# A change to a kernel

A Trainium2 kernel in raw Bass. Each change is traced through the code before it is run; then its result is given, and at the end why.

## The inputs

From the reference program:

~~~python
kernel_name = 'mk_prb_d1_jaxref_r8_8176f8'
_drawn_inputs = setup_inputs
def setup_inputs(seed: int=0):
    np.random.seed(seed)
    _w = jnp.asarray
    def _L0_attn_setup():
        import jax, jax.numpy as jnp
        import numpy as np
        B, S, D, H, DH = (4, 256, 128, 16, 64)
        SCALE = 1.0 / DH ** 0.5
        LN_EPS = 1e-05
        def _layer_norm(x, gamma, beta):
            mu = jnp.mean(x, axis=-1, keepdims=True)
            var = jnp.mean(jnp.square(x - mu), axis=-1, keepdims=True)
            return gamma * (x - mu) * jax.lax.rsqrt(var + LN_EPS) + beta
        key = jax.random.key(seed)
        ks = jax.random.split(key, 5)
        h = jax.random.normal(ks[0], (B, S, D), dtype=jnp.float32)
        Wq = SCALE * jax.random.normal(ks[1], (D, H * DH), dtype=jnp.float32)
        Wk = SCALE * jax.random.normal(ks[2], (D, H * DH), dtype=jnp.float32)
        Wv = SCALE * jax.random.normal(ks[3], (D, H * DH), dtype=jnp.float32)
        Wo = SCALE * jax.random.normal(ks[4], (H * DH, D), dtype=jnp.float32)
        gamma = jnp.ones((D,), dtype=jnp.float32)
        beta = jnp.zeros((D,), dtype=jnp.float32)
        return {'h': h, 'Wq': Wq, 'Wk': Wk, 'Wv': Wv, 'Wo': Wo, 'gamma': gamma, 'beta': beta}
    _L0_attn_in = _L0_attn_setup()
    def _L0_ffn_setup():
        import jax, jax.numpy as jnp
        import numpy as np
        D_MODEL, D_FF, N_EXPERTS, TOP_K = (128, 256, 8, 2)
        B, S = (2, 256)
        key = jax.random.key(seed)
        ks = jax.random.split(key, 6)
        sd = 1.0 / np.sqrt(D_MODEL)
        sf = 1.0 / np.sqrt(D_FF)
        return {'x': jax.random.normal(ks[0], (B, S, D_MODEL), jnp.float32), 'router_w': jax.random.normal(ks[1], (N_EXPERTS, D_MODEL), jnp.float32) * sd, 'gate_w': jax.random.normal(ks[2], (N_EXPERTS, D_MODEL, D_FF), jnp.float32) * sd, 'gate_b': jnp.zeros((N_EXPERTS, D_FF), jnp.float32), 'up_w': jax.random.normal(ks[3], (N_EXPERTS, D_MODEL, D_FF), jnp.float32) * sd, 'up_b': jnp.zeros((N_EXPERTS, D_FF), jnp.float32), 'down_w': jax.random.normal(ks[4], (N_EXPERTS, D_FF, D_MODEL), jnp.float32) * sf, 'down_b': jnp.zeros((N_EXPERTS, D_MODEL), jnp.float32)}
    _L0_ffn_in = _L0_ffn_setup()
    _d = {'L0_attn_h': _L0_attn_in['h'], 'L0_attn_Wq': _L0_attn_in['Wq'], 'L0_attn_Wk': _L0_attn_in['Wk'], 'L0_attn_Wv': _L0_attn_in['Wv'], 'L0_attn_Wo': _L0_attn_in['Wo'], 'L0_attn_gamma': _L0_attn_in['gamma'], 'L0_attn_beta': _L0_attn_in['beta'], 'L0_ffn_router_w': _L0_ffn_in['router_w'], 'L0_ffn_gate_w': _L0_ffn_in['gate_w'], 'L0_ffn_gate_b': _L0_ffn_in['gate_b'], 'L0_ffn_up_w': _L0_ffn_in['up_w'], 'L0_ffn_up_b': _L0_ffn_in['up_b'], 'L0_ffn_down_w': _L0_ffn_in['down_w'], 'L0_ffn_down_b': _L0_ffn_in['down_b']}
    _x0 = _d['L0_attn_h']
    _d['L0_attn_h'] = jax.random.normal(jax.random.fold_in(jax.random.key(seed), 1), (4, 512, 128), dtype=_x0.dtype)
    del _x0
    return _d
def setup_inputs(seed=0):
    import zlib
    import numpy as np
    out = dict(_drawn_inputs(seed))
    spreads = {'L0_attn_gamma': (1.0, 0.2),
     'L0_attn_beta': (0.0, 0.1),
     'L0_ffn_gate_b': (0.0, 0.339),
     'L0_ffn_up_b': (0.0, 0.336),
     'L0_ffn_down_b': (0.0, 0.1)}
    factors = {}
    for name, (base, spread) in spreads.items():
        noise = np.random.default_rng([zlib.crc32(name.encode()), seed]).standard_normal(out[name].shape)
        drawn = base * np.exp(spread * noise) if base else spread * noise
        out[name] = jnp.asarray(drawn.astype(out[name].dtype))
    for name, factor in factors.items():
        out[name] = (out[name] * factor).astype(out[name].dtype)
    return out
~~~

## The kernel

This version passes the check below. Parts that the changes do not touch are left out, as marked.

~~~python
from contextlib import ExitStack
import concourse.bass as bass
from concourse import mybir
ALU = mybir.AluOpType
ACT = mybir.ActivationFunctionType
AX = mybir.AxisListType
F32 = mybir.dt.float32
F32R = mybir.dt.float32r
P = 128
B, S, D = 4, 512, 128
T = B * S
NT = T // P
TB = S // P
DH = 64
NP = 8
E = 8
F = 256
NF = F // P
EPS = 1e-5
SCALE = DH ** -0.5
def layer_kernel(nc: bass.Bass, x, wq, wk, wv, wo, gamma, beta, router_w,
# ... lines 22 to 24 left out
    with ExitStack() as ctx:
        def sb(name, shape, dt=F32):
            return ctx.enter_context(nc.sbuf_tensor(name, shape, dt))
        def sem(name):
            return ctx.enter_context(nc.semaphore(name))
        ident = sb("ident", [P, P])
        ones = sb("ones", [P, P])
        ones_r = sb("ones_r", [P, P], F32R)
        pick = sb("pick", [P, TB])
        rest = sb("rest", [P, NT, D])
        xn = sb("xn", [P, NT, D])
        xt_hi = sb("xt_hi", [P, T], F32R)
        xt_lo = sb("xt_lo", [P, T], F32R)
        gb = sb("gb", [P, 2, D])
        prob = sb("prob", [P, NT, E])
        above = sb("above", [P, NT, E, E])[:, :, :, :]
        rank = sb("rank", [P, NT, E])[:, :, :]
        biast = sb("biast", [P, 2, E * NF])
        bias_now = sb("bias_now", [P, 2, 2, NF])
        down_bias = sb("down_bias", [E, D])
        small = sb("small", [P, 8, NT])
        stats = sb("stats", [P, NT, 6])
        mv = sb("mv", [P, NT, 2])
        stats2 = sb("stats2", [P, NT, 6])
        mv2 = sb("mv2", [P, NT, 2])
        rows = sb("rows", [P, 2, D])
        grow = sb("grow", [1, 2, D])
        rw_hi = sb("rw_hi", [P, E], F32R)
        rw_lo = sb("rw_lo", [P, E], F32R)
        wqk_hi = sb("wqk_hi", [P, 2, NP * P], F32R)
        wqk_lo = sb("wqk_lo", [P, 2, NP * P], F32R)
        wv_hi = sb("wv_hi", [P, NP * P], F32R)
        wv_lo = sb("wv_lo", [P, NP * P], F32R)
        wo_sb = sb("wo_sb", [P, NP, D])
        v_now = sb("v_now", [P, TB, NP * P])
# ... lines 60 to 64 left out
        q_top = sb("q_top", [P, 2, P])
# ... lines 66 to 75 left out
        wd = [sb(f"wd{i}", [P, NF, D])[:, :, :] for i in range(2)]
        hid = [sb(f"hid{i}", [P, NF, S])[:, :, :] for i in range(2)]
        gated = [sb(f"gated{c}", [P, S])[:, :] for c in range(NF)]
        probt = sb("probt", [E, S])[:, :]
        raw = probs[:, 1, :, :, :].rearrange("p k h s -> p (k h s)")
        wqk = raw[:, 0:2 * NP * P].rearrange("p (a n) -> p a n", a=2)
        wv_in = raw[:, 2 * NP * P:3 * NP * P]
        bias_rows, router_rows = rows[0:2 * E * NF, 0, :], rows[0:E, 1, :]
        psum = ctx.enter_context(nc.psum_tensor("psum", [P, 8, 512], F32))
        sc_bank, mx_bank = 0, 4
        v_bank = k_bank = 6
        q_bank = 7
        o_psum = psum[:, 6, :]
# ... lines 89 to 94 stand in the diff
        rows_loaded = sem("rows_loaded")
        wqk_loaded = sem("wqk_loaded")
        wo_loaded = sem("wo_loaded")
        const_made = sem("const_made")
        pick_made = sem("pick_made")
        wv_rounded = sem("wv_rounded")
        wv_split = sem("wv_split")
        wqk_rounded = sem("wqk_rounded")
        w_split = sem("w_split")
# ... lines 104 to 109 stand in the diff
        xt_hi_ready = sem("xt_hi_ready")
        xt_lo_ready = sem("xt_lo_ready")
        rows_turned = sem("rows_turned")
        rows_kept = sem("rows_kept")
        logits_ready = sem("logits_ready")
        logits_kept = sem("logits_kept")
        v_ready = sem("v_ready")
        v_kept = sem("v_kept")
# ... lines 118 to 128 left out
        top_scores = sem("top_scores")
        top_ready = sem("top_ready")
# ... lines 131 to 160 left out
        UNITS = NP * B
        LAST = UNITS - 1
        def slice_of(u):
            if u == 0:
                return None
            b, j = (u - 1) // NP, (u - 1) % NP
            if j < TB:
                return (TB * b + j, 1) if b else None
            return (TB * (b + 1) + j - TB, 0) if b + 1 < B else None
        def slices_before(u):
# ... lines 171 to 177 stand in the diff
        @block.tensor
        def _(pe):
            def turn(b, bank):
                for k in range(TB):
                    pe.wait_ge(xn_ready, TB * b + k + 1)
                    mm = pe.transpose(psum[:, bank, P * k:P * k + P], xn[:, TB * b + k, :], ident[:, :])
                mm.then_inc(xt_turned, 1)
# ... lines 185 to 194 stand in the diff
                cols, tok = slice(512 * half, 512 * half + 512), slice(P * t, P * t + P)
                o = psum[:, bank, :]
                pe.matmul(o, xt_hi[:, tok], wv_hi[:, cols], start=True, stop=False)
                pe.matmul(o, xt_hi[:, tok], wv_lo[:, cols], start=False, stop=False)
                pe.matmul(o, xt_lo[:, tok], wv_hi[:, cols], start=False, stop=True).then_inc(v_ready, 1)
            def route_logits(b, bank):
                pe.wait_ge(xt_lo_ready, b + 1)
                for t in range(TB * b, TB * b + TB):
                    at = E * (t % TB)
                    o, tok = psum[:, bank, at:at + E], slice(P * t, P * t + P)
                    pe.matmul(o, xt_hi[:, tok], rw_hi[:, :], start=True, stop=False)
                    pe.matmul(o, xt_hi[:, tok], rw_lo[:, :], start=False, stop=False)
                    mm = pe.matmul(o, xt_lo[:, tok], rw_hi[:, :], start=False, stop=True)
                mm.then_inc(logits_ready, 1)
            def project(u):
                b, pair = u // NP, u % NP
                tok, cols = slice(S * b, S * b + S), slice(P * pair, P * pair + P)
                if pair == 0:
                    pe.wait_ge(xt_lo_ready, b + 1)
# ... lines 214 to 217 left out
                for which, bank in ((1, k_bank), (0, q_bank)):
                    o = psum[:, bank, :]
# ... lines 220 to 226 left out
            def scores_for_max(u, qt):
# ... lines 228 to 232 left out
                for h in range(2):
                    of = slice(DH * h, DH * h + DH)
                    mm = pe.matmul(psum[:, mx_bank + h, :], q_hi[of, par, P * qt:P * qt + P], k_hi[of, par, :],
                                   start=True, stop=True)
                mm.then_inc(top_scores, 1)
            def turn_max(u):
                pe.wait_ge(top_ready, 4 * u + 4)
                pe.transpose(turned, q_top[:, u % 2, :], ident[:, :]).then_inc(top_turned, 1)
            def scores(u, kt):
                par, keys = u % 2, slice(P * kt, P * kt + P)
                for n, (of_k, of_q) in enumerate(((k_hi, q_hi), (k_lo, q_hi), (k_hi, q_lo))):
                    for h in range(2):
                        of = slice(DH * h, DH * h + DH)
                        pe.matmul(psum[:, sc_bank + 2 * (kt % 2) + h, :], of_k[of, par, keys], of_q[of, par, :],
                                  start=(n == 0), stop=False)
            def scores_shift(u, kt):
                for h in range(2):
                    of = slice(DH * h, DH * h + DH)
                    mm = pe.matmul(psum[:, sc_bank + 2 * (kt % 2) + h, :], ones_r[of, :], shift[of, u % 2, :],
                                   start=False, stop=True)
                mm.then_inc(scores_ready, 1)
            def values(u, kt):
                pair, par = u % NP, u % 2
                for h in range(2):
                    at = P * pair + DH * h
                    mm = pe.matmul(o_psum[DH * h:DH * h + DH, :], v_now[:, kt, at:at + DH],
                                   probs[:, par, kt, h, :], start=(kt == 0), stop=(kt == TB - 1))
                if kt == TB - 1:
                    mm.then_inc(pv_done, 1)
            def denominators(u):
# ... lines 263 to 265 left out
                for h in range(2):
                    mm = pe.matmul(den_psum[DH * h:DH * h + DH, :], ones[:, 0:DH], psums[:, u % 2, h, :],
                                   start=True, stop=True)
                mm.then_inc(den_ready, 1)
            def last_denominators():
                pe.wait_ge(part_sums, 2 * LAST + 1)
                pe.wait_ge(inv_ready, 2 * LAST)
                for h in range(2):
                    parts = (psums[:, LAST % 2, h, :], probs[:, LAST % 2, 2, h, :], probs[:, LAST % 2, 3, h, :])
                    for i, part in enumerate(parts):
                        mm = pe.matmul(den_psum[DH * h:DH * h + DH, :], ones[:, 0:DH], part,
                                       start=(i == 0), stop=(i == len(parts) - 1))
                mm.then_inc(den_ready, 1)
            def output_share(u):
                pe.wait_ge(o_ready, u + 1)
                bank = share_bank(u)
                for t in range(TB):
                    mm = pe.matmul(psum[:, bank, P * t:P * t + P], o_norm[:, P * t:P * t + P],
                                   wo_sb[:, u % NP, :], start=True, stop=True)
                mm.then_inc(wo_ready, 1)
            def unit(u):
                more = u + 1 < UNITS
                pe.wait_ge(lo_ready, 2 * u + 2)
                pe.wait_ge(*((probs_ready, 4 * u - 1) if u else (v_kept, 2 * TB)))
                scores(u, 0)
                if u:
                    pe.wait_ge(probs_ready, 4 * u)
                scores(u, 1)
# ... lines 294 to 303 stand in the diff
                if slice_of(u):
                    project_v(*slice_of(u), v_bank)
                if more:
                    pe.wait_ge(lo_ready, 2 * u + 4)
                if u >= 2:
                    output_share(u - 2)
                if more:
                    scores_for_max(u + 1, 1)
                if u >= 1:
                    pe.wait_ge(v_kept, max(slices_before(u + 1), v_needed(u - 1)))
# ... lines 314 to 322 left out
                scores_shift(u, 2)
                pe.wait_ge(probs_ready, 4 * u + 2)
                scores(u, 3)
                scores_shift(u, 3)
                if more:
                    scores_for_max(u + 1, 3)
                if u + 2 < UNITS:
# ... lines 330 to 339 stand in the diff
                for k in range(TB):
                    mm = pe.transpose(psum[0:E, probt_bank, P * k:P * k + P], prob[:, TB * b + k, :], ident[:, :])
                mm.then_inc(probt_turned, 1)
            def routed_bias(b):
                pe.wait_ge(probt_kept, b + 1)
                if b:
                    pe.wait_ge(bias_kept, b)
                for k in range(TB):
                    mm = pe.matmul(psum[:, probt_bank + 1, P * k:P * k + P], probt[:, P * k:P * k + P],
                                   down_bias[:, :], start=True, stop=True)
                mm.then_inc(bias_ready, 1)
            def gate_up(e, par, blk, c, first):
                step = 8 * e + 2 * blk + c
                if not (first and blk == 0):
                    pe.wait_ge(hid_ready, step - 1)
                tok, f = slice(S * blk, S * blk + S), slice(P * c, P * c + P)
                for which in range(2):
                    o = psum[:, gate_bank + 2 * c + which, :]
                    pe.matmul(o, w_hi[par][:, which, f], xt_hi[:, tok], start=True, stop=False)
                    pe.matmul(o, w_lo[par][:, which, f], xt_hi[:, tok], start=False, stop=False)
                    mm = pe.matmul(o, w_hi[par][:, which, f], xt_lo[:, tok], start=False, stop=True)
                mm.then_inc(gate_ready, 1)
            def down(e, par, blk, first):
# ... lines 363 to 366 left out
                for t in range(TB):
                    for c in range(NF):
                        mm = pe.matmul(psum[:, down_bank + blk % 2, P * t:P * t + P],
                                       hid[blk % 2][:, c, P * t:P * t + P], wd[par][:, c, :],
                                       start=(c == 0), stop=(c == NF - 1))
                mm.then_inc(down_ready, 1)
            def expert(e, par, first):
                pe.wait_ge(w_parted, 2 * e + 2)
                for blk in range(B):
                    for c in range(NF):
                        gate_up(e, par, blk, c, first)
                    if blk:
                        down(e, par, blk - 1, first)
# ... lines 380 to 401 stand in the diff
            for u in range(UNITS):
                unit(u)
            pe.wait_ge(o_copied, LAST)
            pe.wait_ge(probs_ready, 4 * LAST + 4)
            for kt in range(TB):
                values(LAST, kt)
            last_denominators()
# ... lines 409 to 418 left out
            for blk in range(2, B):
                for c in range(NF):
# ... lines 421 to 426 left out
            for blk in range(B):
                for c in range(NF):
                    gate_up(1, 1, blk, c, False)
                turn_prob(blk)
                down(*((1, 1, blk - 1) if blk else (0, 0, B - 1)), False)
                routed_bias(blk)
            with pe.Fori(1, E // 2) as twice:
                for par in range(2):
                    expert(2 * twice + par, par, False)
# ... lines 436 to 441 stand in the diff
            def copy_xt(b, bank):
                act.wait_ge(xt_turned, b + 1)
                act.activation(xt_hi[:, S * b:S * b + S], psum[:, bank, :], ACT.Copy).then_inc(xt_hi_ready, 1)
            def keep_v(n, t, half, bank):
                act.wait_ge(v_ready, n + 1)
                act.activation(v_now[:, t % TB, 512 * half:512 * half + 512], psum[:, bank, :], ACT.Copy)\
                   .then_inc(v_kept, 1)
            def keep_logits(b, bank):
                act.wait_ge(logits_ready, b + 1)
                act.activation(prob[:, TB * b:TB * b + TB, :].rearrange("p t e -> p (t e)"),
                               psum[:, bank, 0:TB * E], ACT.Copy).then_inc(logits_kept, 1)
            def upper(u):
                par = u % 2
                act.wait_ge(qk_ready, 2 * u + 1)
                act.activation(k_hi[:, par, :], psum[:, k_bank, :], ACT.Copy).then_inc(hi_ready, 1)
                act.wait_ge(qk_ready, 2 * u + 2)
                act.activation(q_hi[:, par, :], psum[:, q_bank, :], ACT.Copy).then_inc(hi_ready, 1)
# ... lines 459 to 461 left out
            def guess_inverse(u):
                act.wait_ge(den_ready, u + 1)
                act.activation(guess[:, :], den_psum, ACT.Ln).then_inc(log_ready, 1)
                act.wait_ge(log_ready, u + 1)
                act.activation(guess[:, :], guess[:, :], ACT.Exp, scale=-1.0).then_inc(guess_ready, 1)
            def copy_share(u):
# ... lines 468 to 470 left out
                act.activation(share[:, :], psum[:, share_bank(u), :], ACT.Copy).then_inc(share_copied, 1)
            def exponent(u, kt):
                act.wait_ge(scores_ready, 4 * u + kt + 1)
                bank = sc_bank + 2 * (kt % 2)
                act.activation(probs[:, u % 2, kt, :, :], psum[:, bank:bank + 2, :], ACT.Exp, scale=SCALE)\
                   .then_inc(probs_ready, 1)
            def unit(u):
                if u >= 2:
                    act.wait_ge(sums_ready, u - 1)
                if u == LAST:
                    act.wait_ge(shifted, 1)
                    act.activation(prob[:, :, :], prob[:, :, :], ACT.Exp).then_inc(exp_ready, 1)
# ... lines 483 to 485 left out
                if slice_of(u):
                    keep_v(slices_before(u), *slice_of(u), v_bank)
                exponent(u, 1)
                if u >= 2:
                    copy_share(u - 2)
                if u >= 1:
                    copy_output(u - 1)
                    guess_inverse(u - 1)
                exponent(u, 2)
# ... lines 495 to 504 stand in the diff
                if not (isinstance(e, int) and e == 0 and blk == 0):
                    act.wait_ge(hid_ready, step - 1)
                act.activation(gated[c], psum[:, gate_bank + 2 * c, :], ACT.Silu,
                               bias=bias_now[:, par, 0, c:c + 1]).then_inc(silu_ready, 1)
            def expert(e, par):
                act.wait_ge(bias_set, e + 1)
                for blk in range(B):
# ... lines 512 to 536 stand in the diff
                unit(u)
            copy_output(LAST)
            guess_inverse(LAST)
            copy_share(LAST - 1)
            act.wait_ge(bias_set, 1)
            for blk in range(B):
                for c in range(NF):
# ... lines 544 to 547 left out
            for blk in range(B):
                for c in range(NF):
# ... lines 550 to 553 left out
                act.activation(probt, psum[0:E, probt_bank, :], ACT.Copy).then_inc(probt_kept, 1)
                if blk == 2:
                    act.wait_ge(base_var, 1)
                    act.activation(small[:, 1, :], small[:, 0, :], ACT.Sqrt).then_inc(base_root, 1)
            with act.Fori(1, E // 2) as twice:
# ... lines 559 to 561 left out
        def _(dve):
            step = 0
            def variances(b):
                nonlocal step
                dve.wait_ge(x_loaded[b], 16)
                for t in range(TB * b, TB * b + TB):
                    dve.bn_stats(stats[:, t, :], rest[:, t, :]).then_inc(stat_step, 1)
                step += TB
                dve.wait_ge(stat_step, step)
                for t in range(TB * b, TB * b + TB):
                    dve.bn_aggr(mv[:, t, :], stats[:, t, :]).then_inc(stat_step, 1)
                step += TB
                dve.wait_ge(stat_step, step)
                g = slice(TB * b, TB * b + TB)
                dve.tensor_scalar(small[:, 0, g], mv[:, g, 1], EPS, None, ALU.add).then_inc(var_ready, 1)
# ... lines 577 to 600 stand in the diff
                dve.tensor_reduce(small[:, 4, :], prob[:, :, :], AX.X, ALU.max).then_inc(route_step, 1)
                dve.wait_ge(route_step, 1)
                top = small[:, 4, :].unsqueeze(2).to_broadcast([P, NT, E])
                dve.tensor_tensor(prob[:, :, :], prob[:, :, :], top, ALU.subtract).then_inc(shifted, 1)
            inv = small[:, 6, :].unsqueeze(2).to_broadcast([P, NT, E])
            def route_softmax():
                dve.wait_ge(exp_ready, 1)
                dve.tensor_reduce(small[:, 5, :], prob[:, :, :], AX.X, ALU.add).then_inc(route_step, 1)
                dve.wait_ge(route_step, 2)
                dve.reciprocal(small[:, 6, :], small[:, 5, :]).then_inc(route_step, 1)
                dve.wait_ge(route_step, 3)
                dve.tensor_tensor(prob[:, :, :], prob[:, :, :], inv, ALU.mult).then_inc(route_step, 1)
            def route_compare():
                dve.wait_ge(route_step, 4)
                for k in range(E):
                    for lo, hi, op in ((0, k + 1, ALU.is_gt), (k + 1, E, ALU.is_ge)):
                        if hi > lo:
                            other = prob[:, :, k:k + 1].to_broadcast([P, NT, hi - lo])
                            dve.tensor_tensor(above[:, :, lo:hi, k], other, prob[:, :, lo:hi], op)\
                               .then_inc(route_step, 1)
            compared = 4 + 2 * E - 1
            def route_rank():
                dve.wait_ge(route_step, compared)
                dve.tensor_reduce(rank, above, AX.X, ALU.add).then_inc(route_step, 1)
            def route_weights():
                dve.wait_ge(route_step, compared + 1)
                dve.scalar_tensor_tensor(out=prob[:, :, :], in0=rank, scalar=2.0, in1=prob[:, :, :],
                                         op0=ALU.is_lt, op1=ALU.mult).then_inc(route_step, 1)
                dve.wait_ge(route_step, compared + 2)
                dve.tensor_reduce(small[:, 5, :], prob[:, :, :], AX.X, ALU.add).then_inc(route_step, 1)
                dve.wait_ge(route_step, compared + 3)
                dve.tensor_scalar(small[:, 5, :], small[:, 5, :], 1e-9, None, ALU.add).then_inc(route_step, 1)
                dve.wait_ge(route_step, compared + 4)
                dve.reciprocal(small[:, 6, :], small[:, 5, :]).then_inc(route_step, 1)
                dve.wait_ge(route_step, compared + 5)
                dve.tensor_tensor(prob[:, :, :], prob[:, :, :], inv, ALU.mult).then_inc(prob_ready, 1)
            def add_routed_bias(b):
                dve.wait_ge(bias_ready, b + 1)
                dve.wait_ge(y_added, TB * b + TB)
                part = rest[:, TB * b:TB * b + TB, :].rearrange("p t d -> p (t d)")
                dve.tensor_tensor(part, psum[:, probt_bank + 1, :], part, ALU.add).then_inc(bias_kept, 1)
            def lower(u):
                par = u % 2
                dve.wait_ge(hi_ready, 2 * u + 1)
                dve.tensor_tensor(k_lo[:, par, :], psum[:, k_bank, :], k_hi[:, par, :].bitcast(F32), ALU.subtract)\
                   .then_inc(lo_ready, 1)
                dve.wait_ge(hi_ready, 2 * u + 2)
                dve.tensor_tensor(q_lo[:, par, :], psum[:, q_bank, :], q_hi[:, par, :].bitcast(F32), ALU.subtract)\
                   .then_inc(lo_ready, 1)
            def maximum(u, qt):
                dve.wait_ge(top_scores, 4 * u + qt + 1)
                tops = q_top[:, u % 2, :].rearrange("p (h t) -> p h t", h=2)
                dve.tensor_reduce(tops[:, :, qt], psum[:, mx_bank:mx_bank + 2, :], AX.X, ALU.max).then_inc(top_ready, 1)
            def set_shift(u):
                dve.wait_ge(top_turned, u + 1)
                dve.tensor_tensor(shift[:, u % 2, :].rearrange("p (t q) -> p t q", t=TB),
                                  turned.unsqueeze(1).to_broadcast([P, TB, P]),
                                  pick[:, :].unsqueeze(2).to_broadcast([P, TB, P]), ALU.mult).then_inc(shift_ready, 1)
            def invert(u):
# ... lines 660 to 662 left out
                dve.tensor_tensor(inv_den[:, :], den_psum, guess[:, :], ALU.mult).then_inc(inv_ready, 1)
            def invert_more(u):
                dve.wait_ge(inv_ready, 2 * u + 1)
                dve.scalar_tensor_tensor(out=inv_den[:, :], in0=inv_den[:, :], scalar=2.0, in1=guess[:, :],
                                         op0=ALU.subtract, op1=ALU.mult).then_inc(inv_ready, 1)
            def unit(u):
                more = u + 1 < UNITS
                if u == LAST:
                    route_shift()
                    route_softmax()
                    route_compare()
# ... lines 674 to 681 stand in the diff
                    invert(u - 1)
                if u == LAST:
                    route_rank()
                    route_weights()
                if more:
                    maximum(u + 1, 3)
                if u >= 1:
                    invert_more(u - 1)
                if more:
# ... lines 691 to 698 stand in the diff
                dve.tensor_scalar(bias_now[:, par, :, :], biast[:, :, bass.ds(NF * e, NF)], 0.0, None, ALU.add)\
                   .then_inc(bias_set, 1)
                dve.wait_ge(bias_set, e + 1)
            def multiply(e, par, blk, c):
                step = 8 * e + 2 * blk + c
                dve.wait_ge(silu_ready, step + 1)
                if not (isinstance(e, int) and e == 0 and blk < 2):
                    dve.wait_ge(down_ready, 4 * e + blk - 1)
                dve.scalar_tensor_tensor(out=hid[blk % 2][:, c, :], in0=psum[:, gate_bank + 2 * c + 1, :],
                                         scalar=bias_now[:, par, 1, c:c + 1], in1=gated[c], op0=ALU.add, op1=ALU.mult)\
                   .then_inc(hid_ready, 1)
            def add_expert(e, blk, first=False):
# ... lines 711 to 714 left out
                for k in range(TB):
# ... lines 716 to 718 left out
                    dve.scalar_tensor_tensor(out=rest[:, t, :], in0=psum[:, down_bank + blk % 2, P * k:P * k + P],
                                             scalar=prob[:, t, bass.ds(e, 1)], in1=rest[:, t, :],
                                             op0=ALU.mult, op1=ALU.add).then_inc(y_added, 1)
            def expert(e, par, between=None):
                set_bias(e, par)
                for blk in range(B):
                    for c in range(NF):
# ... lines 726 to 732 left out
            def base_variances(b, done):
                g = slice(TB * b, TB * b + TB)
                dve.wait_ge(added, NP * b + NP)
                for t in range(TB * b, TB * b + TB):
                    dve.bn_stats(stats2[:, t, :], xn[:, t, :]).then_inc(base_step, 1)
# ... lines 738 to 740 left out
                dve.wait_ge(base_step, done + 2 * TB)
                return done + 2 * TB
            variances(0)
            roots(slice(0, TB), 1)
            norm(0)
            dve.wait_ge(wqk_loaded, 32)
            dve.tensor_copy(wqk_hi[:, :, 0:2 * P], wqk[:, :, 0:2 * P]).then_inc(w_split, 1)
# ... lines 748 to 766 stand in the diff
            dve.wait_ge(prob_ready, 1)
            set_bias(0, 0)
            invert(LAST)
            invert_more(LAST)
            done = 0
            for blk in range(B):
                for c in range(NF):
# ... lines 774 to 778 left out
            def between(blk):
# ... lines 780 to 783 left out
                if blk == 1:
                    dve.tensor_scalar(small[:, 0, :], mv2[:, :, 1], EPS, None, ALU.add).then_inc(base_var, 1)
                if blk == 3:
                    dve.wait_ge(base_root, 1)
                    done = reciprocal_root(dve, small, slice(0, NT), base_step, done)
            expert(1, 1, between)
            with dve.Fori(1, E // 2) as twice:
# ... lines 791 to 793 left out
            for b in range(B):
                if b == B - 1:
                    add_expert(E - 1, b)
                g = slice(TB * b, TB * b + TB)
                dve.wait_ge(y_added, 4 * (4 * (E - 1) + b) + TB)
                dve.tensor_tensor(xn[:, g, :], xn[:, g, :], rest[:, g, :], ALU.add).then_inc(out_ready, 1)
        @block.gpsimd
        def _(pool):
            def normalise(u):
# ... lines 803 to 806 left out
                pool.tensor_tensor(o_norm[:, :], o_raw[:, u % 2, :], inv_den[:, :], ALU.mult).then_inc(o_ready, 1)
            def add_share(u):
                b = u // NP
# ... lines 810 to 812 left out
                total = xn[:, TB * b:TB * b + TB, :].rearrange("p t d -> p (t d)")
                pool.tensor_tensor(total, total, share[:, :], ALU.subtract).then_inc(added, 1)
            def first_sums(u):
# ... lines 816 to 819 left out
                pool.tensor_tensor(psums[:, par, :, :], probs[:, par, 0, :, :], probs[:, par, 1, :, :], ALU.add)\
                    .then_inc(part_sums, 1)
            def other_sums(u):
# ... lines 823 to 826 left out
                pool.tensor_tensor(psums[:, 2, :, :], probs[:, par, 2, :, :], probs[:, par, 3, :, :], ALU.add)\
                    .then_inc(part_sums, 1)
                pool.wait_ge(part_sums, 2 * u + 2)
                pool.tensor_tensor(psums[:, par, :, :], psums[:, par, :, :], psums[:, 2, :, :], ALU.add)\
# ... lines 831 to 839 left out
            def split(twice, par, first):
# ... lines 841 to 844 left out
                pool.tensor_tensor(w_hi[par], w_in[par], ones[:, 0:1].unsqueeze(2).to_broadcast([P, 2, F]), ALU.mult)\
                    .then_inc(w_parted, 1)
                pool.wait_ge(w_parted, 2 * e + 1)
                pool.tensor_tensor(w_lo[par], w_in[par], w_hi[par].bitcast(F32), ALU.subtract).then_inc(w_parted, 1)
            pool.memset(ident[:, :], 0.0).then_inc(const_made, 1)
            pool.memset(ones[:, :], 1.0).then_inc(const_made, 1)
            pool.wait_ge(const_made, 2)
            pool.affine_select(out=ident[:, :], in_=ident[:, :], compare_op=ALU.not_equal, fill=1.0,
                               base=0, pattern=[[-1, P]], channel_multiplier=1).then_inc(const_made, 1)
            pool.memset(ones_r[:, :].bitcast(F32), 1.0).then_inc(const_made, 1)
            pool.memset(q_top[:, :, :], 0.0).then_inc(const_made, 1)
            pool.wait_ge(const_made, 5)
# ... lines 857 to 862 stand in the diff
                pool.tensor_tensor(wv_lo[:, cols], wv_in[:, cols], wv_hi[:, cols].bitcast(F32), ALU.subtract)\
                    .then_inc(wv_split, 1)
            pool.wait_ge(wqk_rounded, 1)
            pool.tensor_tensor(wqk_lo[:, :, 2 * P:], wqk[:, :, 2 * P:], wqk_hi[:, :, 2 * P:].bitcast(F32), ALU.subtract)\
                .then_inc(w_split_all, 1)
            split(0, 0, True)
            for u in range(UNITS):
# ... lines 870 to 875 left out
            with pool.Fori(1, E // 2) as twice:
                for par in range(2):
                    split(twice, par, False)
            pool.wait_ge(base_step, 2 * NT + 5)
            for n, (by, op) in enumerate(((mv2[:, :, 0:1], ALU.subtract), (small[:, 2, :].unsqueeze(2), ALU.mult),
                                          (gb[:, 0:1, :], ALU.mult), (gb[:, 1:2, :], ALU.add))):
                if n:
                    pool.wait_ge(normed, n)
                pool.tensor_tensor(xn[:, :, :], xn[:, :, :], by.to_broadcast([P, NT, D]), op).then_inc(normed, 1)
        @block.sync
        def _(sp):
# ... lines 887 to 893 left out
            sp.dma_start(rest[:, 0:TB, :], xr[:, 0:TB, :]).then_inc(x_loaded[0], 16)
            sp.dma_start(wqk[:, 0, :], wq).then_inc(wqk_loaded, 16)
            sp.dma_start(wqk[:, 1, :], wk).then_inc(wqk_loaded, 16)
            sp.dma_start(rows[0:E * NF, 0, :], gate_b.rearrange("e (c p) -> (e c) p", p=P))\
              .then_inc(rows_loaded, 16)
            sp.dma_start(rows[E * NF:2 * E * NF, 0, :], up_b.rearrange("e (c p) -> (e c) p", p=P))\
              .then_inc(rows_loaded, 16)
            sp.dma_start(router_rows, router_w).then_inc(rows_loaded, 16)
            sp.dma_start(grow[:, 0, :], gamma.rearrange("(a n) -> a n", a=1)).then_inc(rows_loaded, 16)
            sp.dma_start(grow[:, 1, :], beta.rearrange("(a n) -> a n", a=1)).then_inc(rows_loaded, 16)
            sp.dma_start(down_bias[:, :], down_b).then_inc(rows_loaded, 16)
            for b in range(1, B):
                sp.dma_start(rest[:, TB * b:TB * b + TB, :], xr[:, TB * b:TB * b + TB, :])\
# ... lines 907 to 910 left out
            with sp.Fori(1, E // 2) as twice:
# ... lines 912 to 916 left out
            for b in range(B):
                sp.wait_ge(out_ready, b + 1)
                sp.dma_start(outr[:, TB * b:TB * b + TB, :], xn[:, TB * b:TB * b + TB, :]).then_inc(stored, 16)
            sp.wait_ge(stored, 16 * B)
def reciprocal_root(dve, small, g, stat_step, step):
    dve.reciprocal(small[:, 2, g], small[:, 1, g]).then_inc(stat_step, 1)
    dve.wait_ge(stat_step, step + 1)
    dve.tensor_tensor(small[:, 3, g], small[:, 2, g], small[:, 2, g], ALU.mult).then_inc(stat_step, 1)
    dve.wait_ge(stat_step, step + 2)
    dve.tensor_tensor(small[:, 3, g], small[:, 3, g], small[:, 0, g], ALU.mult).then_inc(stat_step, 1)
    dve.wait_ge(stat_step, step + 3)
    dve.tensor_scalar(small[:, 3, g], small[:, 3, g], -0.5, 1.5, ALU.mult, ALU.add).then_inc(stat_step, 1)
    dve.wait_ge(stat_step, step + 4)
    dve.tensor_tensor(small[:, 2, g], small[:, 2, g], small[:, 3, g], ALU.mult).then_inc(stat_step, 1)
    dve.wait_ge(stat_step, step + 5)
    return step + 5
# ... lines 933 to 954 left out
~~~

## The check

Each version is built for the chip and then run in the instruction-level simulator with its race detector on. The run must end, and the outputs must be finite and agree with the reference within bounds. A version can fail by a data race, a semaphore race, a deadlock, NaN or inf, wrong values, a read of memory that it has not written, or a refusal by the build. The simulator fills memory that was never written with NaN and refuses most reads of bytes that still belong to an earlier tile.

## Change 1, to the kernel above

~~~diff
--- before.py
+++ after.py
@@ -89,6 +89,7 @@
         den_psum = psum[:, 7, :]
         turned = psum[:, mx_bank, 0:P]
         turn_bank = 5
+        rows_bank = 3
         gate_bank, down_bank, probt_bank = 0, 4, 6
         x_loaded = [sem(f"x_loaded{b}") for b in range(B)]
         wv_loaded = sem("wv_loaded")
@@ -104,6 +105,7 @@
         w_split_all = sem("w_split_all")
         stat_step = sem("stat_step")
         var_ready = sem("var_ready")
+        var_log = sem("var_log")
         root_ready = sem("root_ready")
         xn_ready = sem("xn_ready")
         xt_turned = sem("xt_turned")
@@ -171,7 +173,7 @@
             return 2 * TB + sum(slice_of(i) is not None for i in range(u))
         def v_needed(u):
             b, pair = u // NP, u % NP
-            return NP * b + (2 * TB if pair >= TB else TB)
+            return NP * b + (2 * TB if pair >= TB or b == 0 else TB)
         def share_bank(u):
             return 7 if u < LAST - 1 else 6
         block = ctx.enter_context(nc.Block())
@@ -185,10 +187,10 @@
             def turn_rows():
                 pe.wait_ge(rows_loaded, 96)
                 n = 2 * E * NF
-                pe.transpose(psum[:, mx_bank, 0:n], bias_rows, ident[0:n, 0:n])
-                pe.transpose(psum[:, mx_bank, 64:64 + E], router_rows, ident[0:E, 0:E])
+                pe.transpose(psum[:, rows_bank, 0:n], bias_rows, ident[0:n, 0:n])
+                pe.transpose(psum[:, rows_bank, 64:64 + E], router_rows, ident[0:E, 0:E])
                 for a in range(2):
-                    mm = pe.matmul(psum[:, mx_bank, 128 + D * a:128 + D * a + D], ones[0:1, :], grow[:, a, :],
+                    mm = pe.matmul(psum[:, rows_bank, 128 + D * a:128 + D * a + D], ones[0:1, :], grow[:, a, :],
                                    start=True, stop=True)
                 mm.then_inc(rows_turned, 1)
             def project_v(t, half, bank):
@@ -294,10 +296,10 @@
                 pe.wait_ge(shift_ready, u + 1)
                 scores_shift(u, 0)
                 scores_shift(u, 1)
-                if 2 <= u <= 4:
-                    pe.wait_ge(xt_lo_ready, u)
-                if u == 0 or 5 <= u <= 7:
-                    pe.wait_ge(logits_kept, u - 3 if u else 1)
+                if 3 <= u <= 5:
+                    pe.wait_ge(xt_lo_ready, u - 1)
+                if u == 0 or 6 <= u <= 8:
+                    pe.wait_ge(logits_kept, u - 4 if u else 1)
                 if more:
                     scores_for_max(u + 1, 0)
                     pe.wait_ge(lo_ready, 2 * u + 3)
@@ -330,10 +332,10 @@
                     project(u + 2)
                 if more:
                     turn_max(u + 1)
-                if 1 <= u <= 3:
-                    turn(u, turn_bank)
-                if 4 <= u <= 6:
-                    route_logits(u - 3, turn_bank)
+                if 2 <= u <= 4:
+                    turn(u - 1, turn_bank)
+                if 5 <= u <= 7:
+                    route_logits(u - 4, turn_bank)
             def turn_prob(b):
                 if b:
                     pe.wait_ge(probt_kept, b)
@@ -380,22 +382,20 @@
                     elif not first:
                         down(e - 1, 1 - par, B - 1, False)
             pe.wait_ge(const_made, 3)
+            turn_rows()
             turn(0, turn_bank)
-            turn_rows()
-            pe.wait_ge(wv_split, 1)
-            pe.wait_ge(xt_lo_ready, 1)
-            for t in range(2):
-                project_v(t, 0, t)
-            pe.wait_ge(rows_kept, 4)
             project(0)
-            for t in range(2, TB):
-                project_v(t, 0, t)
             for t in range(TB):
                 scores_for_max(0, t)
                 if t == 0:
                     pe.wait_ge(wv_split, 2)
-                pe.wait_ge(v_kept, t + 1)
-                project_v(t, 1, t)
+                for half in range(2):
+                    n = 2 * t + half
+                    if n == rows_bank:
+                        pe.wait_ge(rows_kept, 4)
+                    if n >= 4:
+                        pe.wait_ge(v_kept, n - 3)
+                    project_v(t, half, n % 4)
             turn_max(0)
             project(1)
             route_logits(0, turn_bank)
@@ -436,6 +436,11 @@
             down(E - 1, 1, B - 1, False)
         @block.scalar
         def _(act):
+            def inverse_root(g, n):
+                act.wait_ge(var_ready, n)
+                act.activation(small[:, 1, g], small[:, 0, g], ACT.Ln).then_inc(var_log, 1)
+                act.wait_ge(var_log, 1 if n == 1 else 2)
+                act.activation(small[:, 2, g], small[:, 1, g], ACT.Exp, scale=-0.5).then_inc(root_ready, 1)
             def round_wv(half):
                 cols = slice(512 * half, 512 * half + 512)
                 act.activation(wv_hi[:, cols], wv_in[:, cols], ACT.Copy).then_inc(wv_rounded, 1)
@@ -495,10 +500,12 @@
                 exponent(u, 3)
                 if u + 2 < UNITS:
                     upper(u + 2)
-                if 1 <= u <= 3:
-                    copy_xt(u, turn_bank)
-                if 4 <= u <= 6:
-                    keep_logits(u - 3, turn_bank)
+                if 2 <= u <= 4:
+                    copy_xt(u - 1, turn_bank)
+                if 5 <= u <= 7:
+                    keep_logits(u - 4, turn_bank)
+                if u == 1:
+                    inverse_root(slice(TB, NT), 4)
             def gate(e, par, blk, c):
                 step = 8 * e + 2 * blk + c
                 act.wait_ge(gate_ready, step + 1)
@@ -512,25 +519,17 @@
                     for c in range(NF):
                         gate(e, par, blk, c)
             act.dma_start(wv_in, wv).then_inc(wv_loaded, 16)
-            act.preload_act_table_set("sqrt_and_others")
-            act.wait_ge(var_ready, 1)
-            act.activation(small[:, 1, 0:TB], small[:, 0, 0:TB], ACT.Sqrt).then_inc(root_ready, 1)
+            act.preload_act_table_set("natural_log_exp_and_others")
+            inverse_root(slice(0, TB), 1)
             act.wait_ge(wv_loaded, 16)
             round_wv(0)
             round_wv(1)
             copy_xt(0, turn_bank)
+            upper(0)
             act.wait_ge(wqk_loaded, 32)
             act.activation(wqk_hi[:, :, 2 * P:], wqk[:, :, 2 * P:], ACT.Copy).then_inc(wqk_rounded, 1)
-            for t in range(2):
-                keep_v(t, t, 0, t)
-            upper(0)
-            for t in range(2, TB):
-                keep_v(t, t, 0, t)
-            for t in range(TB):
-                keep_v(TB + t, t, 1, t)
-            act.wait_ge(var_ready, 4)
-            act.activation(small[:, 1, TB:NT], small[:, 0, TB:NT], ACT.Sqrt).then_inc(root_ready, 1)
-            act.preload_act_table_set("natural_log_exp_and_others")
+            for n in range(2 * TB):
+                keep_v(n, n // 2, n % 2, n % 4)
             upper(1)
             keep_logits(0, turn_bank)
             for u in range(UNITS):
@@ -577,24 +576,33 @@
             def roots(g, n):
                 nonlocal step
                 dve.wait_ge(root_ready, n)
-                step = reciprocal_root(dve, small, g, stat_step, step)
+                for out, a, b in ((3, 2, 2), (3, 3, 0), (3, None, None), (2, 2, 3)):
+                    if a is None:
+                        dve.tensor_scalar(small[:, 3, g], small[:, 3, g], -0.5, 1.5, ALU.mult, ALU.add)\
+                           .then_inc(stat_step, 1)
+                    else:
+                        dve.tensor_tensor(small[:, out, g], small[:, a, g], small[:, b, g], ALU.mult)\
+                           .then_inc(stat_step, 1)
+                    step += 1
+                    dve.wait_ge(stat_step, step)
             def norm(b):
                 for t in range(TB * b, TB * b + TB):
-                    dve.tensor_scalar(xn[:, t, :], rest[:, t, :], mv[:, t, 0:1], small[:, 2, t:t + 1],
-                                      ALU.subtract, ALU.mult).then_inc(xn_ready, 1)
+                    dve.scalar_tensor_tensor(out=xn[:, t, :], in0=rest[:, t, :], scalar=mv[:, t, 0:1],
+                                             in1=small[:, 2, t:t + 1].to_broadcast([P, D]),
+                                             op0=ALU.subtract, op1=ALU.mult).then_inc(xn_ready, 1)
             def lower_xt(b, bank):
                 dve.wait_ge(xt_hi_ready, b + 1)
                 dve.tensor_tensor(xt_lo[:, S * b:S * b + S], psum[:, bank, :],
                                   xt_hi[:, S * b:S * b + S].bitcast(F32), ALU.subtract).then_inc(xt_lo_ready, 1)
             def keep_rows():
                 dve.wait_ge(rows_turned, 1)
-                dve.tensor_copy(biast[:, :, :].rearrange("p a n -> p (a n)"), psum[:, mx_bank, 0:2 * E * NF])\
+                dve.tensor_copy(biast[:, :, :].rearrange("p a n -> p (a n)"), psum[:, rows_bank, 0:2 * E * NF])\
                    .then_inc(rows_kept, 1)
-                dve.tensor_copy(rw_hi[:, :], psum[:, mx_bank, 64:64 + E]).then_inc(rows_kept, 1)
-                dve.tensor_copy(gb[:, :, :].rearrange("p a n -> p (a n)"), psum[:, mx_bank, 128:128 + 2 * D])\
+                dve.tensor_copy(rw_hi[:, :], psum[:, rows_bank, 64:64 + E]).then_inc(rows_kept, 1)
+                dve.tensor_copy(gb[:, :, :].rearrange("p a n -> p (a n)"), psum[:, rows_bank, 128:128 + 2 * D])\
                    .then_inc(rows_kept, 1)
                 dve.wait_ge(rows_kept, 3)
-                dve.tensor_tensor(rw_lo[:, :], psum[:, mx_bank, 64:64 + E], rw_hi[:, :].bitcast(F32), ALU.subtract)\
+                dve.tensor_tensor(rw_lo[:, :], psum[:, rows_bank, 64:64 + E], rw_hi[:, :].bitcast(F32), ALU.subtract)\
                    .then_inc(rows_kept, 1)
             def route_shift():
                 dve.wait_ge(logits_kept, B)
@@ -674,8 +682,15 @@
                 if more:
                     maximum(u + 1, 0)
                     maximum(u + 1, 1)
-                if u < 3:
-                    norm(u + 1)
+                if u == 0:
+                    variances(1)
+                    variances(2)
+                if u == 1:
+                    variances(3)
+                if u == 2:
+                    roots(slice(TB, NT), 2)
+                if 2 <= u <= 4:
+                    norm(u - 1)
                 if more:
                     maximum(u + 1, 2)
                 if u >= 1:
@@ -691,8 +706,8 @@
                     set_shift(u + 1)
                 if u + 2 < UNITS:
                     lower(u + 2)
-                if 1 <= u <= 3:
-                    lower_xt(u, turn_bank)
+                if 2 <= u <= 4:
+                    lower_xt(u - 1, turn_bank)
             def set_bias(e, par):
                 if not isinstance(e, int) or e:
                     dve.wait_ge(silu_ready, 8 * e)
@@ -748,19 +763,13 @@
             dve.wait_ge(w_split, 1)
             dve.tensor_tensor(wqk_lo[:, :, 0:2 * P], wqk[:, :, 0:2 * P], wqk_hi[:, :, 0:2 * P].bitcast(F32),
                               ALU.subtract).then_inc(w_split, 1)
+            keep_rows()
             lower_xt(0, turn_bank)
-            keep_rows()
-            variances(1)
             lower(0)
-            maximum(0, 0)
-            variances(2)
-            maximum(0, 1)
-            variances(3)
-            maximum(0, 2)
-            maximum(0, 3)
             dve.wait_ge(pick_made, 2)
+            for t in range(TB):
+                maximum(0, t)
             set_shift(0)
-            roots(slice(TB, NT), 2)
             lower(1)
             for u in range(UNITS):
                 unit(u)
@@ -857,6 +866,7 @@
             pool.tensor_tensor(pick[:, :], ident[:, 0:TB], ident[:, DH:DH + TB], ALU.add).then_inc(pick_made, 1)
             pool.wait_ge(pick_made, 1)
             pool.tensor_scalar(pick[:, :], pick[:, :], -1.0, None, ALU.mult).then_inc(pick_made, 1)
+            pool.wait_ge(xn_ready, TB)
             for half in range(2):
                 cols = slice(512 * half, 512 * half + 512)
                 pool.wait_ge(wv_rounded, half + 1)
~~~

### Trace

1. The diff in order.
- Names: `rows_bank = 3` and `var_log` are new. `v_needed` asks 2*TB for every unit of batch 0.
- PE helpers: `turn_rows` writes bank 3 instead of bank 4.
- PE unit: waits and turns of batches 1 to 3 move one unit later (turns at u=2..4, logits at u=5..7).
- PE prologue: rows first, then turn, `project(0)`, and all eight V slices round-robin over banks 0..3.
- ACT: `inverse_root` (Ln, Exp) replaces Sqrt. `upper(0)` moves ahead of the wqk rounding, and `keep_v` runs n=0..7.
- DVE: `roots` has four steps, `norm` uses `scalar_tensor_tensor`, and `variances(1..3)` and the second `roots` move into units 0..2. `pick_made` is waited on before the maxima.
- Pool: an added wait `xn_ready >= TB`.

2. Does bank 3 collide? `turn_rows` writes it after `rows_loaded` 96 and `const_made` 3. DVE reads it in `keep_rows` after `rows_turned`. The next PE write to bank 3 is `project_v` with n=3, behind `pe.wait_ge(rows_kept, 4)`, which counts all four DVE reads. `turn(0)` goes to bank 5 meanwhile, a different bank. The two transposes and two ones-matmuls use columns 0:32, 64:72, 128:384; start clears bits, not data, as the Trainium skill's PSUM page says, and nothing accumulates there.

3. Bank 4 lost its `rows_kept` wait before the first maxima. It no longer holds rows, so nothing is owed there. Bank 5 holds the turned x, read by ACT then DVE; `project(0)` waits `xt_lo_ready` 1 before `scores_for_max(0, 0)`, and lower_xt follows `xt_hi_ready`. Both readers are covered. `route_logits(0)` reads rw_hi and rw_lo, and PE already passed rows_kept 4 at n=3.

4. V slices by hand. PE order n=0..7 is (t,half) = (0,0),(0,1),(1,0)...(3,1), banks 0,1,2,3,0,1,2,3. ACT's `keep_v(n, n // 2, n % 2, n % 4)` gives the same tiles and banks, with v_ready n+1. At n=4 PE waits `v_kept >= 1`, so bank 0 has been copied; n=7 waits 4, bank 3. Unit 0 waits v_kept 8 before `scores(0, 0)`, so banks 0..3 are free. The removed `wv_split` 1 and `xt_lo_ready` 1 waits are replaced by `wv_split` 2 at t=0 and by project(0)'s own wait. With halves interleaved, a count of 4 would not mean half 0 is complete; `or b == 0` raises it to 8. For b >= 1 `slice_of` still issues half 0 first, so NP*b+TB stands.

5. Deadlock in the prologue?
- ACT: inverse_root needs var_ready 1, which DVE gives after `x_loaded[0]`. Then round_wv needs a DMA, copy_xt(0) needs xt_turned, and upper(0) needs qk_ready 1 and 2.
- PE reaches project(0) after turn(0), which needs norm(0). DVE reaches norm(0) after root_ready 1, already given. Then DVE splits the first 2P columns, keeps rows, and lowers xt. No wait points back to a later ACT instruction.
- Lines 214 to 217, the waits of `project`, are left out. DVE fills columns 0:2P, enough for pairs 0 and 1, so the printed data need not come from the ACT rounding now placed after upper(0). The hidden wait cannot be confirmed.
- Pool's `xn_ready` 4 depends on norm(0), and norm(0) on nothing of Pool. `pick_made` and const_made are raised before that wait. Hence wv_split 2 arrives, and ACT's keep_v follows the wqk rounding, which needs only a DMA.

6. Does PE read wqk_hi while ACT writes it? project(0) and project(1) read columns 0:128 and 128:256 of each matrix; ACT writes 256 onward. The bytes are disjoint. The staging in probs[:, 1] is first overwritten by exponent(1, 0). Pool's wv_in reads end before wv_split 2. Its wqk reads end at w_split_all, whose wait is in unprinted lines that this diff leaves alone.

7. ACT's new chain. Ln writes small[:, 1, g] and raises var_log to 1; Exp waits 1. The second call has var_log 2 and root_ready 2, with var_ready 4. Only ACT increments var_log, so the counts are unambiguous. Exp with scale -0.5 of ln(v) gives v^-0.5. DVE then does r*r, times v, times -0.5 plus 1.5, and r times that: a Newton step, each waited on through stat_step. The count is 8 after variances(0) and 12 after roots. `step` is nonlocal, so later waits follow it. small[:, 0, g] reaches DVE ordered through var_ready, ACT and root_ready. Ln and Exp share the preloaded set.

8. Is `norm` legal? in0 is rest, the scalar mv[:, t, 0:1], in1 a [P, 1] stretched to [P, D]; all SBUF starting at partition 0, so the Vector page's quadrant hang does not arise. (rest - mean) * r is the same arithmetic. mv is covered by the stat_step wait, small[:, 2] by the last one in roots.

9. The moved variances. DVE unit 0 runs variances(1) and (2), unit 1 runs (3): var_ready 4. ACT waits for it at the end of unit 1, after upper(3). DVE gets to variances(3) after maximum(2, 1), fed by PE in unit 1, and nothing there needs ACT's later inverse_root. In unit 2 DVE waits root_ready 2, then norm(1). PE's turn(1) ends unit 2 with xn_ready 8. No cycle.

10. Shifted turn_bank use. At u=2 PE turns after turn_max(3), whose top_ready 16 means DVE finished bank 5. ACT copies batch 1 and DVE lowers it. Unit 3 waits `xt_lo_ready` 2 before `scores_for_max(4, 0)`; units 4 and 5 wait 3 and 4. route_logits(1) at u=5 is followed by logits_kept 2 at u=6; u=7 and 8 wait 3 and 4. Consumers: V slices of batch 1 start at slice_of(5) = (4, 0), after unit 3's wait. project(8) runs in unit 6. ACT's indices u-1 and u-4 match PE's. route_shift at LAST finds logits_kept 4.

11. Does DVE write q_top before Pool's memset? The `pick_made` 2 wait now precedes maximum(0, 0), and Pool reaches pick only after const_made 5. That closes the moved write. xn of batch 1 is overwritten by add_share only from unit 8's share on, well after turn(1).

12. Weighing: no fault was found. The riskiest new access is the project_v write to bank 3 where the rows lie, closed by `pe.wait_ge(rows_kept, 4)`; next is upper(0) ahead of the wqk rounding, resting on the first-2P split with its wait unprinted. The forecast is that the version passes.

Verdict before the run: it passes the check (chance of passing: 90 in 100).

### Result

The version passed the check. It also gave the right result on a Trainium2 chip.

## Why change 1 passed

A near version failed with a data race:

~~~text
RaceCondition: Single-core race (core 0)
WRITE(q_top) without proper synchronization with prior op WRITE(q_top) which is Pool instruction #10, but this WRITE is only synchronized with Pool instructions through #8.
Prior Instruction I-5801 :  PL Memset out=[dt.float32@q_top_set:[[256, 128], [1, 256]]] mode=Const constant=0  update:S[const_made]++1
Current Instruction I-4421 : DVE TensorReduce wait:S[top_scores]>=1 out=[dt.float32@q_top_set:[[256, 128], [64, 2]]] in=[dt.float32@psum_set+2048:[[4096, 128], [512, 2], [1, 512]]] op=AluOpType.max axis=AxisListType.X  update:S[top_ready]++1
~~~

From that version to this one:

~~~diff
--- before.py
+++ after.py
@@ -767,7 +767,7 @@
             lower_xt(0, turn_bank)
             lower(0)
+            dve.wait_ge(pick_made, 2)
             for t in range(TB):
                 maximum(0, t)
-            dve.wait_ge(pick_made, 2)
             set_shift(0)
             lower(1)
~~~

`maximum(0, 0)` is the easiest place to break: DVE writes one column of each half of `q_top[:, 0, :]`, a buffer that Pool zeroes with `pool.memset(q_top[:, :, :], 0.0)`. Before the change PE waited `wv_split` 1 ahead of `project(0)`; Pool raises it only after `pool.wait_ge(const_made, 5)`, so DVE inherited the memset through `top_scores`. Change 1 drops that wait. `wv_split` 2 now follows `scores_for_max(0, 0)`, and PE's earlier `const_made` 3 does not cover the `q_top` memset.

`dve.wait_ge(pick_made, 2)` ahead of the maxima restores the order: Pool makes `pick` only after `const_made` 5. The near version differs only in having that wait after the loop. Its message names this pair: Pool Memset I-5801 on `q_top`, instruction #10, against DVE TensorReduce I-4421 waiting `top_scores>=1`, synchronized with Pool only through #8, likely the `affine_select`. The rule comes from the message together with the code: two writes of the same bytes on different engines need a wait chain.

The other moved pieces hold too: `rows_kept` 4 guards bank 3, and `or b == 0` in `v_needed` matches the interleaved V halves.

The trace in hindsight. The forecast was right. Step 11 decided it: it asked about the moved `q_top` write and closed it with `pick_made` 2 behind `const_made` 5, which the near version's race confirms. Step 4's replacement of `wv_split` 1 by `wv_split` 2 holds for the V slices; it does not protect the first maximum, since that wait follows `scores_for_max(0, 0)`, and the trace did not name this lost protection. Steps 5 and 6 left the waits of `project` and of `w_split_all` open because those lines are left out; the pass settles both for the simulator, and the chip run gave the right result.

To carry over. When a prologue is reordered and a wait on another engine is removed or moved later, list every buffer that wait ordered indirectly, including zeroing memsets, and find the new wait ahead of each first write.
